# A change to a kernel

A Trainium2 kernel in Tile for eight cores. Each change is traced through the code before it is run; then its result is given, and at the end why.

## The inputs

From the reference program:

~~~python
kernel_name = 'mk_sandwich_d1_jaxref_r8_8b7ca4'
~~~

The reference program's inputs, by name, type and shape, before any split over the cores:

~~~text
L0_attn_x: bfloat16 [8, 512, 128]
L0_attn_w_qkv: bfloat16 [192, 128]
L0_attn_w_proj: bfloat16 [128, 128]
L0_attn_q_gain: bfloat16 [16]
L0_ffn_centroids: bfloat16 [8, 128]
L0_ffn_ln_g: bfloat16 [8, 128]
L0_ffn_ln_b: bfloat16 [8, 128]
L0_ffn_W1: bfloat16 [8, 128, 512]
L0_ffn_b1: bfloat16 [8, 512]
L0_ffn_W2: bfloat16 [8, 512, 128]
L0_ffn_b2: bfloat16 [8, 128]
~~~

## The kernel

This version passes the check below.

~~~python
import math
import numpy as np
from concourse import mybir
F32 = mybir.dt.float32
BF16 = mybir.dt.bfloat16
F16 = mybir.dt.float16
ALU = mybir.AluOpType
AF = mybir.ActivationFunctionType
AX = mybir.AxisListType
EPS32 = float(np.finfo(np.float32).eps)
LN_EPS = 1e-5
SHIFT = 8.0
SQ8 = math.sqrt(8.0)
CLIP_BF = 9.9837779998779297e-09
ACT_E = (2, 5)
def input_shard_spec():
    return {"L0_attn_x": (("core_a", "core_b", "hbm"), None, None)}
def _rope_tables():
    inv = (1.0 / np.float32(10000.0) ** (np.arange(0, 8, 2, dtype=np.float32) / np.float32(8))).astype(np.float32)
    fr = np.outer(np.arange(512, dtype=np.float32), inv).astype(np.float32)
    c, s = np.cos(fr), np.sin(fr)
    t = np.concatenate([c, c, s, -s], axis=1).astype(np.float32)
    return np.ascontiguousarray(t.reshape(4, 128, 16).transpose(1, 0, 2).reshape(128, 64))
def kernel(tc, ins, outs):
    nc = tc.nc
    x_d = ins["L0_attn_x"]
    wqkv_d, wproj_d, gain_d = ins["L0_attn_w_qkv"], ins["L0_attn_w_proj"], ins["L0_attn_q_gain"]
    cent_d, lng_d, lnb_d = ins["L0_ffn_centroids"], ins["L0_ffn_ln_g"], ins["L0_ffn_ln_b"]
    w1_d, b1_d, w2_d, b2_d = ins["L0_ffn_W1"], ins["L0_ffn_b1"], ins["L0_ffn_W2"], ins["L0_ffn_b2"]
    out = outs[0]
    rope_d = nc.inline_tensor(_rope_tables(), name="rope_tab")
    import contextlib
    with contextlib.ExitStack() as st:
        cp = st.enter_context(tc.sbuf_pool(name="const", bufs=1))
        wk = st.enter_context(tc.sbuf_pool(name="work", bufs=2))
        pp = st.enter_context(tc.sbuf_pool(name="probs", bufs=8))
        hp = st.enter_context(tc.sbuf_pool(name="hpool", bufs=4))
        ps_s = st.enter_context(tc.psum_pool(name="ps_s", bufs=3))
        ps_w = st.enter_context(tc.psum_pool(name="ps_w", bufs=4))
        ps_o = st.enter_context(tc.psum_pool(name="ps_o", bufs=1))
        def wtile(shape, dt, name):
            return ps_w.tile(shape, dt, tag="w", name=name)
        nc.scalar.preload_act_table_set("natural_log_exp_and_others")
        wq = cp.tile([96, 2, 128], BF16, name="wq")
        nc.sync.dma_start(out=wq[:], in_=wqkv_d[:, :].rearrange("(a p) d -> p a d", p=96))
        x_sb = cp.tile([128, 4, 128], BF16, name="x_sb")
        nc.scalar.dma_start(out=x_sb[:], in_=x_d[0, :, :].rearrange("(c p) d -> p c d", p=128))
        rope = cp.tile([128, 4, 16], F32, name="rope")
        nc.sync.dma_start(out=rope[:].rearrange("p c d -> p (c d)"), in_=rope_d[:, :])
        gain = cp.tile([128, 16], BF16, name="gain")
        nc.sync.dma_start(out=gain[:], in_=gain_d[:].partition_broadcast(128))
        w1 = cp.tile([128, 8, 512], BF16, name="w1")
        w2 = cp.tile([128, 8, 4, 128], BF16, name="w2")
        small = cp.tile([8, 7, 128], BF16, name="small")
        nc.sync.dma_start(out=small[:, 1, :], in_=lng_d[:, :])
        nc.sync.dma_start(out=w1[:, 0:4, :], in_=w1_d[0:4, :, :].rearrange("e d f -> d e f"))
        wp = cp.tile([128, 128], BF16, name="wp")
        nc.sync.dma_start(out=wp[:], in_=wproj_d[:, :])
        nc.sync.dma_start(out=w1[:, 4:8, :], in_=w1_d[4:8, :, :].rearrange("e d f -> d e f"))
        nc.sync.dma_start(out=small[:, 0, :], in_=cent_d[:, :])
        nc.sync.dma_start(out=small[:, 2, :], in_=lnb_d[:, :])
        nc.sync.dma_start(out=small[:, 3:7, :].rearrange("p a d -> p (a d)"), in_=b1_d[:, :])
        b2r = cp.tile([8, 128], BF16, name="b2r")
        nc.sync.dma_start(out=b2r[:], in_=b2_d[:, :])
        for hf in range(2):
            es = slice(hf * 4, hf * 4 + 4)
            nc.sync.dma_start(out=w2[:, es, :, :], in_=w2_d[es, :, :].rearrange("e (p j) d -> p e j d", j=4))
        onesf = cp.tile([128, 128], F16, name="onesf")
        nc.gpsimd.memset(onesf[:], 1.0)
        ident = cp.tile([128, 128], F16, name="ident")
        nc.gpsimd.affine_select(out=ident[:], in_=onesf[:], pattern=[[1, 128]], compare_op=ALU.is_equal,
                                fill=0.0, base=0, channel_multiplier=-1)
        identb = cp.tile([128, 128], BF16, name="identb")
        nc.gpsimd.tensor_copy(identb[:], ident[:])
        qkpad = cp.tile([128, 4, 5, 4, 32], F16, name="qkpad")
        nc.gpsimd.memset(qkpad[:, 0, :, :, :], 1.0)
        vaug = cp.tile([128, 4, 4, 9], F16, name="vaug")
        nc.gpsimd.memset(vaug[:], 1.0)
        nc.gpsimd.memset(qkpad[:, 1:4, :, :, :], 1.0)
        nhalf = cp.tile([128, 2], F32, name="nhalf")
        nc.gpsimd.memset(nhalf[:], -0.5)
        desc = cp.tile([128, 8], F32, name="desc")
        nc.gpsimd.iota(desc[:], pattern=[[-1, 8]], base=8, channel_multiplier=0, allow_small_or_imprecise_dtypes=True)
        def ternary(wv, np_, ng, name, dt):
            shp = [np_, ng, 64]
            ss = wk.tile([np_, ng], F32, name=name + "ss")
            nc.vector.tensor_reduce(out=ss[:], in_=wv, axis=AX.X, op=ALU.add, apply_absolute_value=True)
            sc = wk.tile([np_, ng], BF16, name=name + "sc")
            nc.vector.tensor_scalar(out=sc[:], in0=ss[:], scalar1=1.0 / 64, scalar2=CLIP_BF, op0=ALU.mult, op1=ALU.max)
            th = wk.tile([np_, ng], F32, name=name + "th")
            nc.vector.tensor_scalar(out=th[:], in0=sc[:], scalar1=0.5 + 2.0 ** -9, scalar2=None, op0=ALU.mult)
            thb = th[:].unsqueeze(2).to_broadcast(shp)
            a = wk.tile(shp, BF16, name=name + "a")
            b = wk.tile(shp, BF16, name=name + "b")
            nc.vector.scalar_tensor_tensor(out=a[:], in0=wv, scalar=1.0, in1=thb, op0=ALU.mult, op1=ALU.is_gt)
            nc.vector.scalar_tensor_tensor(out=b[:], in0=wv, scalar=-1.0, in1=thb, op0=ALU.mult, op1=ALU.is_gt)
            nc.vector.tensor_tensor(out=a[:], in0=a[:], in1=b[:], op=ALU.subtract)
            nc.vector.tensor_tensor(out=a[:], in0=a[:], in1=sc[:].unsqueeze(2).to_broadcast(shp), op=ALU.mult)
            nc.vector.tensor_tensor(out=b[:], in0=a[:], in1=wv, op=ALU.subtract)
            wt = wk.tile(shp, dt, name=name + "wt")
            nc.vector.tensor_tensor(out=wt[:], in0=wv, in1=b[:], op=ALU.add)
            return wt
        wqt = ternary(wq[:].rearrange("p a (g k) -> p (a g) k", k=64), 96, 4, "tq", BF16)
        wT = cp.tile([128, 352], BF16, name="wT")
        pt = wtile([128, 2, 96], BF16, "pt_wq")
        for a in range(2):
            nc.tensor.transpose(pt[:, a, :], wqt[:, 2 * a:2 * a + 2, :].rearrange("p g k -> p (g k)"), identb[:96, :96])
        ptf = pt[:].rearrange("p a k -> p (a k)")
        nc.vector.tensor_copy(wT[:, 0:160], ptf[:, 0:160])
        ph4 = ptf[:, 0:160].rearrange("p (h t d) -> p h t d", t=2, d=4)
        wsw = wT[:, 160:320].rearrange("p (h t d) -> p h t d", t=2, d=4)
        nc.scalar.copy(wsw[:, :, 0, :], ph4[:, :, 1, :])
        nc.vector.tensor_copy(wsw[:, :, 1, :], ph4[:, :, 0, :])
        nc.scalar.copy(wT[:, 320:352], ptf[:, 160:192])
        mv = cp.tile([128, 4, 2], F32, name="mv")
        for c in range(4):
            bs = wk.tile([128, 6], F32, name="bs")
            nc.vector.bn_stats(out=bs[:], in_=x_sb[:, c, :])
            nc.vector.bn_aggr(out=mv[:, c, :], in_=bs[:])
        vare = cp.tile([128, 4], F32, name="vare")
        nc.vector.tensor_scalar(out=vare[:], in0=mv[:, :, 1], scalar1=LN_EPS, scalar2=None, op0=ALU.add)
        rstd = cp.tile([128, 4], F32, name="rstd")
        nc.scalar.activation(rstd[:], vare[:], AF.Ln)
        nc.scalar.activation(rstd[:], rstd[:], AF.Exp, scale=-0.5)
        nmr = cp.tile([128, 4], F32, name="nmr")
        nc.vector.scalar_tensor_tensor(out=nmr[:], in0=mv[:, :, 0], scalar=-1.0, in1=rstd[:], op0=ALU.mult, op1=ALU.mult)
        epsc = cp.tile([128, 1], F32, name="epsc")
        nc.gpsimd.memset(epsc[:], EPS32)
        gb = cp.tile([128, 20], F32, name="gb")
        nc.gpsimd.memset(gb[:, 16:20], 1.0)
        nc.vector.tensor_scalar(out=gb[:, 0:16], in0=gain[:], scalar1=1.0 / SQ8, scalar2=None, op0=ALU.mult)
        aug = cp.tile([128, 16], F32, name="aug")
        nc.vector.scalar_tensor_tensor(out=aug[:], in0=gain[:], scalar=-1.0, in1=gain[:], op0=ALU.mult, op1=ALU.max)
        augs = cp.tile([128, 4, 4], F16, name="augs")
        nc.vector.tensor_scalar(out=augs[:], in0=aug[:].rearrange("p (r g) -> p g r", g=4), scalar1=-SQ8, scalar2=SHIFT, op0=ALU.mult, op1=ALU.add)
        for c in range(4):
            nc.gpsimd.tensor_copy(qkpad[:, c, 0:4, :, 8], augs[:])
        xl = cp.tile([128, 4, 128], F16, name="xl")
        xT = cp.tile([128, 4, 128], F16, name="xT")
        qkT = cp.tile([128, 5, 512], F16, name="qkT")
        for c in range(4):
            nc.scalar.activation(xl[:, c, :], x_sb[:, c, :], AF.Identity, scale=rstd[:, c:c + 1], bias=nmr[:, c:c + 1])
            px = wtile([128, 128], F16, "px")
            nc.tensor.transpose(px[:], xl[:, c, :], ident[:])
            nc.vector.tensor_copy(xT[:, c, :], px[:])
        def prep(c):
            pq = wtile([128, 352], F32, "pq")
            nc.tensor.matmul(pq[:], lhsT=xT[:, c, :], rhs=wT[:], start=True, stop=True)
            qk3 = pq[:, 0:160].rearrange("p (h d) -> p h d", d=8)
            qs3 = pq[:, 160:320].rearrange("p (h d) -> p h d", d=8)
            sq = wk.tile([128, 20, 8], F32, name="sq")
            nc.scalar.activation(sq[:], qk3, AF.Square)
            ssq = wk.tile([128, 20], F32, name="ssq")
            nc.vector.tensor_reduce(out=ssq[:], in_=sq[:], axis=AX.X, op=ALU.add)
            R = wk.tile([128, 20], F32, name="R")
            nc.scalar.activation(R[:], ssq[:], AF.Ln, scale=0.125, bias=epsc[:])
            nc.scalar.activation(R[:], R[:], AF.Exp, scale=-0.5)
            tA = wk.tile([128, 20, 8], F32, name="tA")
            tB = wk.tile([128, 20, 8], F32, name="tB")
            nc.vector.tensor_tensor(out=tA[:], in0=qk3, in1=rope[:, c, 0:8].unsqueeze(1).to_broadcast([128, 20, 8]), op=ALU.mult)
            nc.vector.tensor_tensor(out=tB[:], in0=qs3, in1=rope[:, c, 8:16].unsqueeze(1).to_broadcast([128, 20, 8]), op=ALU.mult)
            nc.vector.tensor_tensor(out=tA[:], in0=tA[:], in1=tB[:], op=ALU.add)
            nc.vector.tensor_tensor(out=R[:], in0=R[:], in1=gb[:], op=ALU.mult)
            nc.vector.tensor_tensor(out=qkpad[:, c, 0:4, :, 0:8].rearrange("p g r d -> p r g d"),
                                    in0=tA[:, 0:16, :].rearrange("p (r g) d -> p r g d", g=4),
                                    in1=R[:, 0:16].rearrange("p (r g) -> p r g", g=4).unsqueeze(3).to_broadcast([128, 4, 4, 8]), op=ALU.mult)
            nc.vector.tensor_tensor(out=qkpad[:, c, 4, :, 0:8], in0=tA[:, 16:20, :],
                                    in1=R[:, 16:20].unsqueeze(2).to_broadcast([128, 4, 8]), op=ALU.mult)
            nc.scalar.copy(vaug[:, c, :, 0:8], pq[:, 320:352].rearrange("p (h d) -> p h d", d=8))
            pk = wtile([128, 5, 128], F16, "pk")
            for g in range(5):
                nc.tensor.transpose(pk[:, g, :], qkpad[:, c, g, :, :].rearrange("p r d -> p (r d)"), ident[:])
            nc.vector.tensor_copy(qkT[:, :, c * 128:(c + 1) * 128], pk[:])
        def attn(c):
            po = ps_o.tile([128, 16, 9], F32, name="po")
            first = True
            for kb in range(c + 1):
                for r in range(4):
                    s = ps_s.tile([128, 4, 128], F32, tag="s", name="s")
                    nc.tensor.matmul(s[:], lhsT=qkT[32 * r:32 * r + 9, 4, kb * 128:(kb + 1) * 128],
                                     rhs=qkT[32 * r:32 * r + 9, 0:4, c * 128:(c + 1) * 128], start=True, stop=True)
                    P = pp.tile([128, 4, 128], F16, tag="P", name="P")
                    nc.scalar.activation(P[:], s[:], AF.Exp)
                    if kb == c:
                        nc.gpsimd.affine_select(out=P[:], in_=P[:], pattern=[[0, 4], [1, 128]], compare_op=ALU.is_ge,
                                                fill=0.0, base=0, channel_multiplier=-1)
                    for g in range(4):
                        h = 4 * r + g
                        nc.tensor.matmul(po[:, h, :], lhsT=P[:, g, :], rhs=vaug[:, kb, r, :],
                                         start=first, stop=(kb == c), skip_group_check=True)
                        first = False
            return po
        small_T = cp.tile([128, 7, 8], BF16, name="small_T")
        w1g = cp.tile([128, 8, 512], BF16, name="w1g")
        lngT = cp.tile([128, 8], F32, name="lngT")
        b1p = cp.tile([128, 8, 4], BF16, name="b1p")
        negb = cp.tile([128, 8, 4], F32, name="negb")
        wpT = cp.tile([128, 128], BF16, name="wpT")
        b2s = cp.tile([128, 128], BF16, name="b2s")
        esel = cp.tile([128, 8, 128], BF16, name="esel")
        b1rows = cp.tile([128, 128], BF16, name="b1rows")
        ind = cp.tile([128, len(ACT_E), 4, 128], BF16, name="ind")
        bm = cp.tile([128, 8, 4, 8], BF16, name="bm")
        dve_e = [e for e in range(8) if e not in ACT_E]
        def prep_moe_a():
            p1 = wtile([128, 8], BF16, "p_g")
            nc.tensor.transpose(p1[:], small[:, 1, :], identb[:8, :8])
            nc.vector.tensor_copy(lngT[:], p1[:])
            for e in range(8):
                eng = nc.gpsimd if e % 2 else nc.vector
                eng.tensor_scalar(out=w1g[:, e, :], in0=w1[:, e, :], scalar1=lngT[:, e:e + 1], scalar2=None, op0=ALU.mult)
            nc.gpsimd.memset(ind[:], 1.0)
            for i, e in enumerate(ACT_E):
                nc.gpsimd.affine_select(out=ind[:, i, :, :], in_=ind[:, i, :, :], pattern=[[-1, 4], [0, 128]], compare_op=ALU.is_equal,
                                        fill=0.0, base=-4 * e, channel_multiplier=1)
            nc.gpsimd.memset(esel[:], 1.0)
            nc.gpsimd.affine_select(out=esel[:], in_=esel[:], pattern=[[-1, 8], [0, 128]], compare_op=ALU.is_equal,
                                    fill=0.0, base=0, channel_multiplier=1)
            nc.gpsimd.memset(b1rows[:], 0.0)
            nc.gpsimd.memset(b2s[:], 0.0)
            nc.gpsimd.memset(bm[:], 0.0)
        def prep_moe_b():
            wpt = ternary(wp[:].rearrange("p (g k) -> p g k", k=64), 128, 2, "tp", BF16)
            p0 = wtile([128, 128], BF16, "p_wp")
            nc.tensor.transpose(p0[:], wpt[:].rearrange("p g k -> p (g k)"), identb[:])
            nc.vector.tensor_copy(wpT[:], p0[:])
            p1 = wtile([128, 7, 8], BF16, "p_sm")
            for i in (0, 2):
                nc.tensor.transpose(p1[:, i, :], small[:, i, :], identb[:8, :8])
            b1v = small[:, 3:7, :].rearrange("e a d -> e (a d)").rearrange("e (p j) -> e j p", j=4)
            for j in range(4):
                nc.tensor.transpose(p1[:, 3 + j, :], b1v[:, j, :], identb[:8, :8])
            nc.vector.tensor_copy(small_T[:, 0, :], p1[:, 0, :])
            nc.vector.tensor_copy(small_T[:, 2:7, :], p1[:, 2:7, :])
            p2 = wtile([128, 8, 4], F32, "p_b1")
            for e in range(8):
                for j in range(4):
                    nc.tensor.matmul(p2[:, e, j:j + 1], lhsT=w1[:, e, :].rearrange("p (f j) -> p j f", j=4)[:, j, :],
                                     rhs=small_T[:, 2, e:e + 1], start=True, stop=True)
            nc.vector.tensor_tensor(out=b1p[:], in0=p2[:], in1=small_T[:, 3:7, :].rearrange("p j e -> p e j"), op=ALU.add)
            nc.gpsimd.tensor_scalar(out=negb[:], in0=b1p[:], scalar1=-1.0, scalar2=None, op0=ALU.mult)
            p3 = wtile([32, 128], BF16, "p_b1r")
            nc.tensor.transpose(p3[:], b1p[:].rearrange("p e j -> p (e j)"), identb[:])
            nc.vector.tensor_copy(b1rows[0:32, :], p3[:])
            for e in dve_e:
                nc.gpsimd.tensor_copy(bm[:, e, :, e], b1p[:, e, :])
            p4 = wtile([8, 128], F32, "p_b2")
            n = 0
            for e in dve_e:
                for j in range(4):
                    n += 1
                    nc.tensor.matmul(p4[:], lhsT=bm[:, e, j, :], rhs=w2[:, e, j, :], start=(n == 1), stop=(n == 4 * len(dve_e)))
            nc.vector.tensor_tensor(out=b2s[0:8, :], in0=p4[:], in1=b2r[:], op=ALU.add)
        x1t = cp.tile([128, 4, 128], F32, name="x1t")
        ob = cp.tile([128, 4, 128], BF16, name="ob")
        def ln_stats(src, name):
            bs = wk.tile([128, 6], F32, name=name + "b")
            nc.vector.bn_stats(out=bs[:], in_=src)
            m = wk.tile([128, 2], F32, name=name + "m")
            nc.vector.bn_aggr(out=m[:], in_=bs[:])
            return m
        def rsq(out_, in_, n, act):
            if act:
                nc.scalar.activation(out_, in_, AF.Ln)
                nc.scalar.activation(out_, out_, AF.Exp, scale=-0.5)
            else:
                nc.gpsimd.tensor_tensor(out=out_, in0=in_, in1=nhalf[:, 0:n], op=ALU.pow)
        def fin(c, po):
            last = c == 3
            rs = wk.tile([128, 16], F32, name="rs")
            nc.vector.reciprocal(rs[:], po[:, :, 8])
            y = wk.tile([128, 16, 8], F16, name="y")
            nc.vector.tensor_tensor(out=y[:], in0=po[:, :, 0:8], in1=rs[:].unsqueeze(2).to_broadcast([128, 16, 8]), op=ALU.mult)
            yf = y[:].rearrange("p h d -> p (h d)")
            junk = wk.tile([128, 128], F16, name="junk")
            ysq = wk.tile([128, 1], F32, name="ysq")
            nc.scalar.activation(junk[:], yf, AF.Square, accum_out=ysq[:])
            eb = wk.tile([128, 1], F32, name="eb")
            nc.gpsimd.tensor_scalar(out=eb[:], in0=ysq[:], scalar1=LN_EPS / 128, scalar2=LN_EPS * EPS32, op0=ALU.mult, op1=ALU.add)
            pyT = wtile([128, 128], F16, "pyT")
            nc.tensor.transpose(pyT[:], yf, ident[:])
            yT = wk.tile([128, 128], F16, name="yT")
            nc.vector.tensor_copy(yT[:], pyT[:])
            pa = wtile([128, 128], F32, "pa")
            nc.tensor.matmul(pa[:], lhsT=yT[:], rhs=wpT[:], start=True, stop=True)
            m = ln_stats(pa[:], "la")
            va = wk.tile([128, 1], F32, name="va")
            nc.vector.tensor_tensor(out=va[:], in0=m[:, 1:2], in1=eb[:], op=ALU.add)
            r = wk.tile([128, 1], F32, name="ra")
            rsq(r[:], va[:], 1, last)
            t = wk.tile([128, 128], F32, name="ta")
            nc.vector.tensor_scalar(out=t[:], in0=pa[:], scalar1=m[:, 0:1], scalar2=r[:], op0=ALU.subtract, op1=ALU.mult)
            x1 = x1t[:, c, :]
            nc.vector.tensor_tensor(out=x1, in0=t[:], in1=x_sb[:, c, :], op=ALU.add)
            m2 = ln_stats(x1, "lb")
            ve = wk.tile([128, 2], F32, name="ve")
            nc.vector.tensor_scalar(out=ve[:, 0:1], in0=m2[:, 1:2], scalar1=1.0 + LN_EPS, scalar2=LN_EPS * LN_EPS, op0=ALU.mult, op1=ALU.add)
            nc.gpsimd.tensor_scalar(out=ve[:, 1:2], in0=m2[:, 1:2], scalar1=LN_EPS, scalar2=None, op0=ALU.add)
            r2 = wk.tile([128, 2], F32, name="r2")
            rsq(r2[:, 0:1], ve[:, 0:1], 1, last)
            rsq(r2[:, 1:2], ve[:, 1:2], 1, last)
            zz = wk.tile([128, 128], F16, name="zz")
            nc.vector.tensor_scalar(out=zz[:], in0=x1, scalar1=m2[:, 0:1], scalar2=r2[:, 0:1], op0=ALU.subtract, op1=ALU.mult)
            z = wk.tile([128, 128], F32, name="z")
            nc.gpsimd.tensor_scalar(out=z[:], in0=x1, scalar1=m2[:, 0:1], scalar2=r2[:, 1:2], op0=ALU.subtract, op1=ALU.mult)
            pz = wtile([128, 128], F16, "pz")
            nc.tensor.transpose(pz[:], zz[:], ident[:])
            zT = wk.tile([128, 128], F16, name="zT")
            nc.vector.tensor_copy(zT[:], pz[:])
            pl = wtile([128, 8], F32, "pl")
            nc.tensor.matmul(pl[:], lhsT=zT[:], rhs=small_T[:, 0, :], start=True, stop=True)
            mx = wk.tile([128, 2], F32, name="mx")
            nc.vector.tensor_reduce(out=mx[:, 0:1], in_=pl[:], axis=AX.X, op=ALU.max)
            eq = wk.tile([128, 8], F32, name="eq")
            nc.vector.scalar_tensor_tensor(out=eq[:], in0=pl[:], scalar=mx[:, 0:1], in1=desc[:], op0=ALU.is_equal, op1=ALU.mult)
            nc.vector.tensor_reduce(out=mx[:, 1:2], in_=eq[:], axis=AX.X, op=ALU.max)
            oh = wk.tile([128, 8], F32, name="oh")
            nc.vector.tensor_scalar(out=oh[:], in0=eq[:], scalar1=mx[:, 1:2], scalar2=None, op0=ALU.is_equal)
            return zT, oh, z
        def moe(c, zT, oh, z):
            last = c == 3
            acc = wk.tile([128, 128], F32, name="acc")
            hs = {}
            def up(e):
                ph = wtile([128, 4, 128], F32, "ph")
                on_act = e in ACT_E
                if on_act:
                    nc.tensor.matmul(ph[:], lhsT=b1rows[:], rhs=ind[:, ACT_E.index(e), :, :], start=True, stop=False, skip_group_check=True)
                w1v = w1g[:, e, :].rearrange("p (f j) -> p j f", j=4)
                for j in range(4):
                    nc.tensor.matmul(ph[:, j, :], lhsT=w1v[:, j, :], rhs=zT[:], start=not on_act, stop=True, skip_group_check=True)
                h = hp.tile([128, 4, 128], BF16, name="h")
                if on_act:
                    nc.scalar.activation(h[:], ph[:], AF.Relu)
                else:
                    nc.vector.tensor_tensor(out=h[:], in0=ph[:], in1=negb[:, e, :].unsqueeze(2).to_broadcast([128, 4, 128]), op=ALU.max)
                hs[e] = h
            def down(e):
                h = hs[e]
                py = wtile([128, 128], F32, "py")
                nc.tensor.matmul(py[:], lhsT=esel[:, e, :], rhs=b2s[:], start=True, stop=False)
                for j in range(4):
                    nc.tensor.matmul(py[:], lhsT=h[:, j, :], rhs=w2[:, e, j, :], start=False, stop=(j == 3))
                nc.vector.scalar_tensor_tensor(out=acc[:], in0=py[:], scalar=oh[:, e:e + 1], in1=(z if e == 0 else acc)[:], op0=ALU.mult, op1=ALU.add)
            up(0)
            for e in range(8):
                if e < 7:
                    up(e + 1)
                down(e)
            m = ln_stats(acc[:], "lo")
            v = wk.tile([128, 1], F32, name="vo")
            nc.vector.tensor_scalar(out=v[:], in0=m[:, 1:2], scalar1=LN_EPS, scalar2=None, op0=ALU.add)
            rsq(v[:], v[:], 1, last)
            t = wk.tile([128, 128], F32, name="to")
            nc.vector.tensor_scalar(out=t[:], in0=acc[:], scalar1=m[:, 0:1], scalar2=v[:], op0=ALU.subtract, op1=ALU.mult)
            (nc.vector if last else nc.gpsimd).tensor_tensor(out=ob[:, c, :], in0=t[:], in1=x1t[:, c, :], op=ALU.add)
        pos = []
        prep(0)
        pos.append(attn(0))
        prep(1)
        pos.append(attn(1))
        prep_moe_a()
        prep_moe_b()
        prep(2)
        pos.append(attn(2))
        prep(3)
        pos.append(attn(3))
        for c in range(4):
            moe(c, *fin(c, pos[c]))
        every = cp.tile([128, 8, 512], BF16, name="every")
        with tc.collective(replica_groups=[list(range(8))], shared_outs=[every[:]], sems=1) as cc:
            (recv,) = cc.sems
            inc = cc.remote_dma_broadcast_einops(every[:], ob[:].rearrange("p c d -> p (c d)"), remote_sem=recv, repeat="R p f -> S p R f")
            cc.wait_inc(recv, inc, acquire=[every[:]])
        for c in range(4):
            nc.sync.dma_start(out=out[:, c * 128:(c + 1) * 128, :].rearrange("b p d -> p b d"),
                              in_=every[:].rearrange("p b (c d) -> p b c d", c=4)[:, :, c, :])
~~~

## The check

Each version is built for the chip and then run in the instruction-level simulator with its race detector on. The run must end, and the outputs must be finite and agree with the reference within bounds. A version can fail by a data race, a semaphore race, a deadlock, NaN or inf, wrong values, a read of memory that it has not written, or a refusal by the build. The simulator fills memory that was never written with NaN and refuses most reads of bytes that still belong to an earlier tile. Tile gives a tile its slot at its first write; tiles of one tag take their slots in the order in which the code first writes them, while other ready work may be reordered; a deadlock over slots is found when the kernel is built.

## Change 1, to the kernel above

~~~diff
--- before.py
+++ after.py
@@ -1,3 +1,4 @@
+import contextlib
 import math
 import numpy as np
 from concourse import mybir
@@ -12,7 +13,8 @@
 SHIFT = 8.0
 SQ8 = math.sqrt(8.0)
 CLIP_BF = 9.9837779998779297e-09
-ACT_E = (2, 5)
+BIG = 1.0e30
+ACT_E = ((3, 6), (3, 6), (1, 3, 5, 7), (1, 3, 5, 7))
 def input_shard_spec():
     return {"L0_attn_x": (("core_a", "core_b", "hbm"), None, None)}
 def _rope_tables():
@@ -29,58 +31,71 @@
     w1_d, b1_d, w2_d, b2_d = ins["L0_ffn_W1"], ins["L0_ffn_b1"], ins["L0_ffn_W2"], ins["L0_ffn_b2"]
     out = outs[0]
     rope_d = nc.inline_tensor(_rope_tables(), name="rope_tab")
-    import contextlib
     with contextlib.ExitStack() as st:
+        st.enter_context(tc.block(name="main", schedule_with_timeline_sim=True))
         cp = st.enter_context(tc.sbuf_pool(name="const", bufs=1))
         wk = st.enter_context(tc.sbuf_pool(name="work", bufs=2))
-        pp = st.enter_context(tc.sbuf_pool(name="probs", bufs=8))
+        pp = st.enter_context(tc.sbuf_pool(name="probs", bufs=10))
         hp = st.enter_context(tc.sbuf_pool(name="hpool", bufs=4))
-        ps_s = st.enter_context(tc.psum_pool(name="ps_s", bufs=3))
-        ps_w = st.enter_context(tc.psum_pool(name="ps_w", bufs=4))
+        ps_s = st.enter_context(tc.psum_pool(name="ps_s", bufs=2))
+        ps_w = st.enter_context(tc.psum_pool(name="ps_w", bufs=2))
+        ps_h = st.enter_context(tc.psum_pool(name="ps_h", bufs=2))
         ps_o = st.enter_context(tc.psum_pool(name="ps_o", bufs=1))
+        ps_y = st.enter_context(tc.psum_pool(name="ps_y", bufs=1))
         def wtile(shape, dt, name):
             return ps_w.tile(shape, dt, tag="w", name=name)
         nc.scalar.preload_act_table_set("natural_log_exp_and_others")
         wq = cp.tile([96, 2, 128], BF16, name="wq")
         nc.sync.dma_start(out=wq[:], in_=wqkv_d[:, :].rearrange("(a p) d -> p a d", p=96))
         x_sb = cp.tile([128, 4, 128], BF16, name="x_sb")
-        nc.scalar.dma_start(out=x_sb[:], in_=x_d[0, :, :].rearrange("(c p) d -> p c d", p=128))
+        nc.gpsimd.dma_start(out=x_sb[:], in_=x_d[0, :, :].rearrange("(c p) d -> p c d", p=128))
         rope = cp.tile([128, 4, 16], F32, name="rope")
         nc.sync.dma_start(out=rope[:].rearrange("p c d -> p (c d)"), in_=rope_d[:, :])
         gain = cp.tile([128, 16], BF16, name="gain")
         nc.sync.dma_start(out=gain[:], in_=gain_d[:].partition_broadcast(128))
+        wp = cp.tile([128, 128], BF16, name="wp")
+        nc.sync.dma_start(out=wp[:], in_=wproj_d[:, :])
+        small = cp.tile([8, 3, 128], BF16, name="small")
+        nc.sync.dma_start(out=small[:, 1, :], in_=lng_d[:, :])
+        nc.sync.dma_start(out=small[:, 2, :], in_=lnb_d[:, :])
+        nc.sync.dma_start(out=small[:, 0, :], in_=cent_d[:, :])
         w1 = cp.tile([128, 8, 512], BF16, name="w1")
         w2 = cp.tile([128, 8, 4, 128], BF16, name="w2")
-        small = cp.tile([8, 7, 128], BF16, name="small")
-        nc.sync.dma_start(out=small[:, 1, :], in_=lng_d[:, :])
-        nc.sync.dma_start(out=w1[:, 0:4, :], in_=w1_d[0:4, :, :].rearrange("e d f -> d e f"))
-        wp = cp.tile([128, 128], BF16, name="wp")
-        nc.sync.dma_start(out=wp[:], in_=wproj_d[:, :])
-        nc.sync.dma_start(out=w1[:, 4:8, :], in_=w1_d[4:8, :, :].rearrange("e d f -> d e f"))
-        nc.sync.dma_start(out=small[:, 0, :], in_=cent_d[:, :])
-        nc.sync.dma_start(out=small[:, 2, :], in_=lnb_d[:, :])
-        nc.sync.dma_start(out=small[:, 3:7, :].rearrange("p a d -> p (a d)"), in_=b1_d[:, :])
-        b2r = cp.tile([8, 128], BF16, name="b2r")
-        nc.sync.dma_start(out=b2r[:], in_=b2_d[:, :])
+        for hf in range(2):
+            nc.sync.dma_start(out=w1[:, hf * 4:hf * 4 + 4, :], in_=w1_d[hf * 4:hf * 4 + 4, :, :].rearrange("e d f -> d e f"))
+        b1r = cp.tile([8, 512], BF16, name="b1r")
+        nc.sync.dma_start(out=b1r[:], in_=b1_d[:, :])
+        b2p = cp.tile([128, 128], BF16, name="b2p")
+        nc.gpsimd.memset(b2p[:], 0.0)
+        nc.sync.dma_start(out=b2p[0:8, :], in_=b2_d[:, :])
         for hf in range(2):
             es = slice(hf * 4, hf * 4 + 4)
             nc.sync.dma_start(out=w2[:, es, :, :], in_=w2_d[es, :, :].rearrange("e (p j) d -> p e j d", j=4))
         onesf = cp.tile([128, 128], F16, name="onesf")
-        nc.gpsimd.memset(onesf[:], 1.0)
+        nc.vector.memset(onesf[:], 1.0)
+        qkpad = cp.tile([128, 4, 5, 4, 32], F16, name="qkpad")
+        nc.vector.memset(qkpad[:], 1.0)
+        L4 = cp.tile([128, 8, 512], BF16, name="L4")
+        nc.vector.memset(L4[:], 0.0)
+        ohTp = cp.tile([128, 4, 128], BF16, name="ohTp")
+        nc.vector.memset(ohTp[:], 0.0)
         ident = cp.tile([128, 128], F16, name="ident")
         nc.gpsimd.affine_select(out=ident[:], in_=onesf[:], pattern=[[1, 128]], compare_op=ALU.is_equal,
                                 fill=0.0, base=0, channel_multiplier=-1)
         identb = cp.tile([128, 128], BF16, name="identb")
         nc.gpsimd.tensor_copy(identb[:], ident[:])
-        qkpad = cp.tile([128, 4, 5, 4, 32], F16, name="qkpad")
-        nc.gpsimd.memset(qkpad[:, 0, :, :, :], 1.0)
         vaug = cp.tile([128, 4, 4, 9], F16, name="vaug")
         nc.gpsimd.memset(vaug[:], 1.0)
-        nc.gpsimd.memset(qkpad[:, 1:4, :, :, :], 1.0)
+        epsc = cp.tile([128, 1], F32, name="epsc")
+        nc.gpsimd.memset(epsc[:], EPS32)
         nhalf = cp.tile([128, 2], F32, name="nhalf")
         nc.gpsimd.memset(nhalf[:], -0.5)
         desc = cp.tile([128, 8], F32, name="desc")
         nc.gpsimd.iota(desc[:], pattern=[[-1, 8]], base=8, channel_multiplier=0, allow_small_or_imprecise_dtypes=True)
+        lnbx = cp.tile([128, 8 * 9], BF16, name="lnbx")
+        nc.gpsimd.memset(lnbx[:], 0.0)
+        gb = cp.tile([128, 20], F32, name="gb")
+        nc.gpsimd.memset(gb[:, 16:20], 1.0)
         def ternary(wv, np_, ng, name, dt):
             shp = [np_, ng, 64]
             ss = wk.tile([np_, ng], F32, name=name + "ss")
@@ -109,9 +124,9 @@
         nc.vector.tensor_copy(wT[:, 0:160], ptf[:, 0:160])
         ph4 = ptf[:, 0:160].rearrange("p (h t d) -> p h t d", t=2, d=4)
         wsw = wT[:, 160:320].rearrange("p (h t d) -> p h t d", t=2, d=4)
-        nc.scalar.copy(wsw[:, :, 0, :], ph4[:, :, 1, :])
+        nc.vector.tensor_copy(wsw[:, :, 0, :], ph4[:, :, 1, :])
         nc.vector.tensor_copy(wsw[:, :, 1, :], ph4[:, :, 0, :])
-        nc.scalar.copy(wT[:, 320:352], ptf[:, 160:192])
+        nc.vector.tensor_copy(wT[:, 320:352], ptf[:, 160:192])
         mv = cp.tile([128, 4, 2], F32, name="mv")
         for c in range(4):
             bs = wk.tile([128, 6], F32, name="bs")
@@ -124,10 +139,6 @@
         nc.scalar.activation(rstd[:], rstd[:], AF.Exp, scale=-0.5)
         nmr = cp.tile([128, 4], F32, name="nmr")
         nc.vector.scalar_tensor_tensor(out=nmr[:], in0=mv[:, :, 0], scalar=-1.0, in1=rstd[:], op0=ALU.mult, op1=ALU.mult)
-        epsc = cp.tile([128, 1], F32, name="epsc")
-        nc.gpsimd.memset(epsc[:], EPS32)
-        gb = cp.tile([128, 20], F32, name="gb")
-        nc.gpsimd.memset(gb[:, 16:20], 1.0)
         nc.vector.tensor_scalar(out=gb[:, 0:16], in0=gain[:], scalar1=1.0 / SQ8, scalar2=None, op0=ALU.mult)
         aug = cp.tile([128, 16], F32, name="aug")
         nc.vector.scalar_tensor_tensor(out=aug[:], in0=gain[:], scalar=-1.0, in1=gain[:], op0=ALU.mult, op1=ALU.max)
@@ -138,26 +149,25 @@
         xl = cp.tile([128, 4, 128], F16, name="xl")
         xT = cp.tile([128, 4, 128], F16, name="xT")
         qkT = cp.tile([128, 5, 512], F16, name="qkT")
-        for c in range(4):
+        def prep(c):
             nc.scalar.activation(xl[:, c, :], x_sb[:, c, :], AF.Identity, scale=rstd[:, c:c + 1], bias=nmr[:, c:c + 1])
             px = wtile([128, 128], F16, "px")
             nc.tensor.transpose(px[:], xl[:, c, :], ident[:])
             nc.vector.tensor_copy(xT[:, c, :], px[:])
-        def prep(c):
             pq = wtile([128, 352], F32, "pq")
             nc.tensor.matmul(pq[:], lhsT=xT[:, c, :], rhs=wT[:], start=True, stop=True)
             qk3 = pq[:, 0:160].rearrange("p (h d) -> p h d", d=8)
             qs3 = pq[:, 160:320].rearrange("p (h d) -> p h d", d=8)
             sq = wk.tile([128, 20, 8], F32, name="sq")
             nc.scalar.activation(sq[:], qk3, AF.Square)
+            tA = wk.tile([128, 20, 8], F32, name="tA")
+            tB = wk.tile([128, 20, 8], F32, name="tB")
+            nc.vector.tensor_tensor(out=tA[:], in0=qk3, in1=rope[:, c, 0:8].unsqueeze(1).to_broadcast([128, 20, 8]), op=ALU.mult)
             ssq = wk.tile([128, 20], F32, name="ssq")
             nc.vector.tensor_reduce(out=ssq[:], in_=sq[:], axis=AX.X, op=ALU.add)
             R = wk.tile([128, 20], F32, name="R")
             nc.scalar.activation(R[:], ssq[:], AF.Ln, scale=0.125, bias=epsc[:])
             nc.scalar.activation(R[:], R[:], AF.Exp, scale=-0.5)
-            tA = wk.tile([128, 20, 8], F32, name="tA")
-            tB = wk.tile([128, 20, 8], F32, name="tB")
-            nc.vector.tensor_tensor(out=tA[:], in0=qk3, in1=rope[:, c, 0:8].unsqueeze(1).to_broadcast([128, 20, 8]), op=ALU.mult)
             nc.vector.tensor_tensor(out=tB[:], in0=qs3, in1=rope[:, c, 8:16].unsqueeze(1).to_broadcast([128, 20, 8]), op=ALU.mult)
             nc.vector.tensor_tensor(out=tA[:], in0=tA[:], in1=tB[:], op=ALU.add)
             nc.vector.tensor_tensor(out=R[:], in0=R[:], in1=gb[:], op=ALU.mult)
@@ -173,86 +183,63 @@
             nc.vector.tensor_copy(qkT[:, :, c * 128:(c + 1) * 128], pk[:])
         def attn(c):
             po = ps_o.tile([128, 16, 9], F32, name="po")
+            units = [(kb, r) for kb in [c] + list(range(c)) for r in range(4)]
+            Ps = {}
             first = True
-            for kb in range(c + 1):
-                for r in range(4):
-                    s = ps_s.tile([128, 4, 128], F32, tag="s", name="s")
-                    nc.tensor.matmul(s[:], lhsT=qkT[32 * r:32 * r + 9, 4, kb * 128:(kb + 1) * 128],
-                                     rhs=qkT[32 * r:32 * r + 9, 0:4, c * 128:(c + 1) * 128], start=True, stop=True)
-                    P = pp.tile([128, 4, 128], F16, tag="P", name="P")
-                    nc.scalar.activation(P[:], s[:], AF.Exp)
-                    if kb == c:
-                        nc.gpsimd.affine_select(out=P[:], in_=P[:], pattern=[[0, 4], [1, 128]], compare_op=ALU.is_ge,
-                                                fill=0.0, base=0, channel_multiplier=-1)
-                    for g in range(4):
-                        h = 4 * r + g
-                        nc.tensor.matmul(po[:, h, :], lhsT=P[:, g, :], rhs=vaug[:, kb, r, :],
-                                         start=first, stop=(kb == c), skip_group_check=True)
-                        first = False
+            for kb, r in units:
+                s = ps_s.tile([128, 4, 128], F32, tag="s", name="s")
+                nc.tensor.matmul(s[:], lhsT=qkT[32 * r:32 * r + 9, 4, kb * 128:(kb + 1) * 128],
+                                 rhs=qkT[32 * r:32 * r + 9, 0:4, c * 128:(c + 1) * 128], start=True, stop=True)
+                P = pp.tile([128, 4, 128], F16, tag="P", name="P")
+                nc.scalar.activation(P[:], s[:], AF.Exp)
+                if kb == c:
+                    nc.gpsimd.affine_select(out=P[:], in_=P[:], pattern=[[0, 4], [1, 128]], compare_op=ALU.is_ge,
+                                            fill=0.0, base=0, channel_multiplier=-1)
+                Ps[kb, r] = P
+            order = units[4:] + units[:4] if c else units
+            n = 0
+            for kb, r in order:
+                for g in range(4):
+                    h = 4 * r + g
+                    nc.tensor.matmul(po[:, h, :], lhsT=Ps[kb, r][:, g, :], rhs=vaug[:, kb, r, :],
+                                     start=first, stop=(kb == order[-1][0]), skip_group_check=True)
+                    first = False
             return po
-        small_T = cp.tile([128, 7, 8], BF16, name="small_T")
+        small_T = cp.tile([128, 3, 8], BF16, name="small_T")
         w1g = cp.tile([128, 8, 512], BF16, name="w1g")
         lngT = cp.tile([128, 8], F32, name="lngT")
-        b1p = cp.tile([128, 8, 4], BF16, name="b1p")
-        negb = cp.tile([128, 8, 4], F32, name="negb")
-        wpT = cp.tile([128, 128], BF16, name="wpT")
-        b2s = cp.tile([128, 128], BF16, name="b2s")
-        esel = cp.tile([128, 8, 128], BF16, name="esel")
-        b1rows = cp.tile([128, 128], BF16, name="b1rows")
-        ind = cp.tile([128, len(ACT_E), 4, 128], BF16, name="ind")
-        bm = cp.tile([128, 8, 4, 8], BF16, name="bm")
-        dve_e = [e for e in range(8) if e not in ACT_E]
-        def prep_moe_a():
-            p1 = wtile([128, 8], BF16, "p_g")
-            nc.tensor.transpose(p1[:], small[:, 1, :], identb[:8, :8])
-            nc.vector.tensor_copy(lngT[:], p1[:])
+        wpT = cp.tile([128, 128], F16, name="wpT")
+        b1f = cp.tile([8, 512], BF16, name="b1f")
+        def prep_proj():
+            wpt = ternary(wp[:].rearrange("p (g k) -> p g k", k=64), 128, 2, "tp", BF16)
+            p0 = wtile([128, 128], BF16, "p_wp")
+            nc.tensor.transpose(p0[:], wpt[:].rearrange("p g k -> p (g k)"), identb[:])
+            sm = wk.tile([128, 2], F32, name="wpm")
+            nc.vector.tensor_reduce(out=sm[:, 0:1], in_=p0[:], axis=AX.X, op=ALU.add)
+            nc.vector.tensor_scalar(out=sm[:, 1:2], in0=sm[:, 0:1], scalar1=-1.0 / 128, scalar2=None, op0=ALU.mult)
+            nc.vector.tensor_scalar(out=wpT[:], in0=p0[:], scalar1=sm[:, 1:2], scalar2=None, op0=ALU.add)
+        def prep_small():
+            p1 = wtile([128, 3, 8], BF16, "p_g")
+            for i in range(3):
+                nc.tensor.transpose(p1[:, i, :], small[:, i, :], identb[:8, :8])
+            nc.vector.tensor_copy(small_T[:], p1[:])
+            nc.vector.tensor_copy(lngT[:], small_T[:, 1, :])
+            nc.gpsimd.tensor_copy(lnbx[:].rearrange("p (e x) -> p e x", x=9)[:, :, 0], small_T[:, 2, :])
+        def prep_moe():
             for e in range(8):
                 eng = nc.gpsimd if e % 2 else nc.vector
                 eng.tensor_scalar(out=w1g[:, e, :], in0=w1[:, e, :], scalar1=lngT[:, e:e + 1], scalar2=None, op0=ALU.mult)
-            nc.gpsimd.memset(ind[:], 1.0)
-            for i, e in enumerate(ACT_E):
-                nc.gpsimd.affine_select(out=ind[:, i, :, :], in_=ind[:, i, :, :], pattern=[[-1, 4], [0, 128]], compare_op=ALU.is_equal,
-                                        fill=0.0, base=-4 * e, channel_multiplier=1)
-            nc.gpsimd.memset(esel[:], 1.0)
-            nc.gpsimd.affine_select(out=esel[:], in_=esel[:], pattern=[[-1, 8], [0, 128]], compare_op=ALU.is_equal,
-                                    fill=0.0, base=0, channel_multiplier=1)
-            nc.gpsimd.memset(b1rows[:], 0.0)
-            nc.gpsimd.memset(b2s[:], 0.0)
-            nc.gpsimd.memset(bm[:], 0.0)
-        def prep_moe_b():
-            wpt = ternary(wp[:].rearrange("p (g k) -> p g k", k=64), 128, 2, "tp", BF16)
-            p0 = wtile([128, 128], BF16, "p_wp")
-            nc.tensor.transpose(p0[:], wpt[:].rearrange("p g k -> p (g k)"), identb[:])
-            nc.vector.tensor_copy(wpT[:], p0[:])
-            p1 = wtile([128, 7, 8], BF16, "p_sm")
-            for i in (0, 2):
-                nc.tensor.transpose(p1[:, i, :], small[:, i, :], identb[:8, :8])
-            b1v = small[:, 3:7, :].rearrange("e a d -> e (a d)").rearrange("e (p j) -> e j p", j=4)
-            for j in range(4):
-                nc.tensor.transpose(p1[:, 3 + j, :], b1v[:, j, :], identb[:8, :8])
-            nc.vector.tensor_copy(small_T[:, 0, :], p1[:, 0, :])
-            nc.vector.tensor_copy(small_T[:, 2:7, :], p1[:, 2:7, :])
-            p2 = wtile([128, 8, 4], F32, "p_b1")
+            p2 = wtile([8, 512], F32, "p_b1")
+            lx = lnbx[:, 0:64].rearrange("p (e x) -> p e x", x=8)
             for e in range(8):
-                for j in range(4):
-                    nc.tensor.matmul(p2[:, e, j:j + 1], lhsT=w1[:, e, :].rearrange("p (f j) -> p j f", j=4)[:, j, :],
-                                     rhs=small_T[:, 2, e:e + 1], start=True, stop=True)
-            nc.vector.tensor_tensor(out=b1p[:], in0=p2[:], in1=small_T[:, 3:7, :].rearrange("p j e -> p e j"), op=ALU.add)
-            nc.gpsimd.tensor_scalar(out=negb[:], in0=b1p[:], scalar1=-1.0, scalar2=None, op0=ALU.mult)
-            p3 = wtile([32, 128], BF16, "p_b1r")
-            nc.tensor.transpose(p3[:], b1p[:].rearrange("p e j -> p (e j)"), identb[:])
-            nc.vector.tensor_copy(b1rows[0:32, :], p3[:])
-            for e in dve_e:
-                nc.gpsimd.tensor_copy(bm[:, e, :, e], b1p[:, e, :])
-            p4 = wtile([8, 128], F32, "p_b2")
-            n = 0
-            for e in dve_e:
-                for j in range(4):
-                    n += 1
-                    nc.tensor.matmul(p4[:], lhsT=bm[:, e, j, :], rhs=w2[:, e, j, :], start=(n == 1), stop=(n == 4 * len(dve_e)))
-            nc.vector.tensor_tensor(out=b2s[0:8, :], in0=p4[:], in1=b2r[:], op=ALU.add)
+                nc.tensor.matmul(p2[:], lhsT=lx[:, e, :], rhs=w1[:, e, :], start=(e == 0), stop=(e == 7))
+            nc.vector.tensor_tensor(out=b1f[:], in0=p2[:], in1=b1r[:], op=ALU.add)
+            for q in range(4):
+                nc.gpsimd.affine_select(out=L4[0:8, 2 * q:2 * q + 2, :], in_=b1f[:].unsqueeze(1).to_broadcast([8, 2, 512]),
+                                        pattern=[[-1, 2], [0, 512]], compare_op=ALU.is_equal,
+                                        fill=-BIG, base=-2 * q, channel_multiplier=1)
         x1t = cp.tile([128, 4, 128], F32, name="x1t")
-        ob = cp.tile([128, 4, 128], BF16, name="ob")
+        r2t = cp.tile([128, 4, 2], F32, name="r2t")
         def ln_stats(src, name):
             bs = wk.tile([128, 6], F32, name=name + "b")
             nc.vector.bn_stats(out=bs[:], in_=src)
@@ -288,21 +275,16 @@
             nc.vector.tensor_tensor(out=va[:], in0=m[:, 1:2], in1=eb[:], op=ALU.add)
             r = wk.tile([128, 1], F32, name="ra")
             rsq(r[:], va[:], 1, last)
-            t = wk.tile([128, 128], F32, name="ta")
-            nc.vector.tensor_scalar(out=t[:], in0=pa[:], scalar1=m[:, 0:1], scalar2=r[:], op0=ALU.subtract, op1=ALU.mult)
             x1 = x1t[:, c, :]
-            nc.vector.tensor_tensor(out=x1, in0=t[:], in1=x_sb[:, c, :], op=ALU.add)
+            nc.vector.scalar_tensor_tensor(out=x1, in0=pa[:], scalar=r[:], in1=x_sb[:, c, :], op0=ALU.mult, op1=ALU.add)
             m2 = ln_stats(x1, "lb")
             ve = wk.tile([128, 2], F32, name="ve")
             nc.vector.tensor_scalar(out=ve[:, 0:1], in0=m2[:, 1:2], scalar1=1.0 + LN_EPS, scalar2=LN_EPS * LN_EPS, op0=ALU.mult, op1=ALU.add)
-            nc.gpsimd.tensor_scalar(out=ve[:, 1:2], in0=m2[:, 1:2], scalar1=LN_EPS, scalar2=None, op0=ALU.add)
-            r2 = wk.tile([128, 2], F32, name="r2")
-            rsq(r2[:, 0:1], ve[:, 0:1], 1, last)
-            rsq(r2[:, 1:2], ve[:, 1:2], 1, last)
+            nc.vector.tensor_scalar(out=ve[:, 1:2], in0=m2[:, 1:2], scalar1=LN_EPS, scalar2=None, op0=ALU.add)
+            r2 = r2t[:, c, :]
+            rsq(r2, ve[:], 2, last)
             zz = wk.tile([128, 128], F16, name="zz")
             nc.vector.tensor_scalar(out=zz[:], in0=x1, scalar1=m2[:, 0:1], scalar2=r2[:, 0:1], op0=ALU.subtract, op1=ALU.mult)
-            z = wk.tile([128, 128], F32, name="z")
-            nc.gpsimd.tensor_scalar(out=z[:], in0=x1, scalar1=m2[:, 0:1], scalar2=r2[:, 1:2], op0=ALU.subtract, op1=ALU.mult)
             pz = wtile([128, 128], F16, "pz")
             nc.tensor.transpose(pz[:], zz[:], ident[:])
             zT = wk.tile([128, 128], F16, name="zT")
@@ -314,64 +296,74 @@
             eq = wk.tile([128, 8], F32, name="eq")
             nc.vector.scalar_tensor_tensor(out=eq[:], in0=pl[:], scalar=mx[:, 0:1], in1=desc[:], op0=ALU.is_equal, op1=ALU.mult)
             nc.vector.tensor_reduce(out=mx[:, 1:2], in_=eq[:], axis=AX.X, op=ALU.max)
-            oh = wk.tile([128, 8], F32, name="oh")
+            oh = wk.tile([128, 8], BF16, name="oh")
             nc.vector.tensor_scalar(out=oh[:], in0=eq[:], scalar1=mx[:, 1:2], scalar2=None, op0=ALU.is_equal)
-            return zT, oh, z
-        def moe(c, zT, oh, z):
+            poh = wtile([8, 128], BF16, "poh")
+            nc.tensor.transpose(poh[:], oh[:], identb[:])
+            nc.vector.tensor_copy(ohTp[0:8, c, :], poh[:])
+            return zT
+        obs = [cp.tile([128, 128], BF16, name=f"ob{c}") for c in range(4)]
+        def moe(c, zT):
             last = c == 3
-            acc = wk.tile([128, 128], F32, name="acc")
+            py = ps_y.tile([128, 128], F32, name="py")
+            oT = ohTp[:, c, :]
             hs = {}
             def up(e):
-                ph = wtile([128, 4, 128], F32, "ph")
-                on_act = e in ACT_E
-                if on_act:
-                    nc.tensor.matmul(ph[:], lhsT=b1rows[:], rhs=ind[:, ACT_E.index(e), :, :], start=True, stop=False, skip_group_check=True)
+                ph = ps_h.tile([128, 4, 128], F32, tag="ph", name="ph")
                 w1v = w1g[:, e, :].rearrange("p (f j) -> p j f", j=4)
+                lv = L4[:, e, :].rearrange("p (f j) -> p j f", j=4)
                 for j in range(4):
-                    nc.tensor.matmul(ph[:, j, :], lhsT=w1v[:, j, :], rhs=zT[:], start=not on_act, stop=True, skip_group_check=True)
+                    nc.tensor.matmul(ph[:, j, :], lhsT=w1v[:, j, :], rhs=zT[:], start=(j == 0), stop=False, skip_group_check=True)
+                for j in range(4):
+                    nc.tensor.matmul(ph[:, j, :], lhsT=lv[:, j, :], rhs=oT, start=False, stop=True, skip_group_check=True)
                 h = hp.tile([128, 4, 128], BF16, name="h")
-                if on_act:
+                if e in ACT_E[c]:
                     nc.scalar.activation(h[:], ph[:], AF.Relu)
                 else:
-                    nc.vector.tensor_tensor(out=h[:], in0=ph[:], in1=negb[:, e, :].unsqueeze(2).to_broadcast([128, 4, 128]), op=ALU.max)
+                    nc.vector.tensor_scalar(out=h[:], in0=ph[:], scalar1=0.0, scalar2=None, op0=ALU.max)
                 hs[e] = h
             def down(e):
-                h = hs[e]
-                py = wtile([128, 128], F32, "py")
-                nc.tensor.matmul(py[:], lhsT=esel[:, e, :], rhs=b2s[:], start=True, stop=False)
                 for j in range(4):
-                    nc.tensor.matmul(py[:], lhsT=h[:, j, :], rhs=w2[:, e, j, :], start=False, stop=(j == 3))
-                nc.vector.scalar_tensor_tensor(out=acc[:], in0=py[:], scalar=oh[:, e:e + 1], in1=(z if e == 0 else acc)[:], op0=ALU.mult, op1=ALU.add)
+                    nc.tensor.matmul(py[:], lhsT=hs[e][:, j, :], rhs=w2[:, e, j, :], start=False, stop=(e == 7 and j == 3))
             up(0)
+            nc.tensor.matmul(py[:], lhsT=oT, rhs=b2p[:], start=True, stop=False)
             for e in range(8):
                 if e < 7:
                     up(e + 1)
                 down(e)
+            acc = wk.tile([128, 128], F32, name="acc")
+            nc.vector.scalar_tensor_tensor(out=acc[:], in0=x1t[:, c, :], scalar=r2t[:, c, 1:2], in1=py[:], op0=ALU.mult, op1=ALU.add)
             m = ln_stats(acc[:], "lo")
             v = wk.tile([128, 1], F32, name="vo")
             nc.vector.tensor_scalar(out=v[:], in0=m[:, 1:2], scalar1=LN_EPS, scalar2=None, op0=ALU.add)
             rsq(v[:], v[:], 1, last)
             t = wk.tile([128, 128], F32, name="to")
             nc.vector.tensor_scalar(out=t[:], in0=acc[:], scalar1=m[:, 0:1], scalar2=v[:], op0=ALU.subtract, op1=ALU.mult)
-            (nc.vector if last else nc.gpsimd).tensor_tensor(out=ob[:, c, :], in0=t[:], in1=x1t[:, c, :], op=ALU.add)
-        pos = []
+            (nc.vector if last else nc.gpsimd).tensor_tensor(out=obs[c][:], in0=t[:], in1=x1t[:, c, :], op=ALU.add)
+        zs = {}
         prep(0)
-        pos.append(attn(0))
+        po = attn(0)
         prep(1)
-        pos.append(attn(1))
-        prep_moe_a()
-        prep_moe_b()
+        prep_proj()
+        prep_small()
+        zs[0] = fin(0, po)
+        po = attn(1)
         prep(2)
-        pos.append(attn(2))
+        prep_moe()
+        zs[1] = fin(1, po)
+        po = attn(2)
         prep(3)
-        pos.append(attn(3))
+        moe(0, zs[0])
+        zs[2] = fin(2, po)
+        po = attn(3)
+        moe(1, zs[1])
+        zs[3] = fin(3, po)
+        moe(2, zs[2])
+        moe(3, zs[3])
+        every = [cp.tile([128, 8, 128], BF16, name=f"every{c}") for c in range(4)]
+        with tc.collective(replica_groups=[list(range(8))], shared_outs=[t[:] for t in every], sems=4) as cc:
+            for c in range(4):
+                inc = cc.remote_dma_broadcast_einops(every[c][:], obs[c][:], remote_sem=cc.sems[c], repeat="R p f -> S p R f")
+                cc.wait_inc(cc.sems[c], inc, acquire=[every[c][:]])
         for c in range(4):
-            moe(c, *fin(c, pos[c]))
-        every = cp.tile([128, 8, 512], BF16, name="every")
-        with tc.collective(replica_groups=[list(range(8))], shared_outs=[every[:]], sems=1) as cc:
-            (recv,) = cc.sems
-            inc = cc.remote_dma_broadcast_einops(every[:], ob[:].rearrange("p c d -> p (c d)"), remote_sem=recv, repeat="R p f -> S p R f")
-            cc.wait_inc(recv, inc, acquire=[every[:]])
-        for c in range(4):
-            nc.sync.dma_start(out=out[:, c * 128:(c + 1) * 128, :].rearrange("b p d -> p b d"),
-                              in_=every[:].rearrange("p b (c d) -> p b c d", c=4)[:, :, c, :])
+            nc.sync.dma_start(out=out[:, c * 128:(c + 1) * 128, :].rearrange("b p d -> p b d"), in_=every[c][:])
~~~

### Trace

1. Hunks in order.
 - `ACT_E` becomes four tuples indexed by chunk, and `BIG = 1.0e30` is new.
 - `tc.block(... schedule_with_timeline_sim=True)` wraps the body.
 - Pools: probs 8→10, `ps_s` 3→2, `ps_w` 4→2, new `ps_h` 2 and `ps_y` 1.
 - Loads: `x_sb` moves to the gpsimd queue, `small` shrinks to [8,3,128], `b1r` and `b2p` are new.
 - Constants: `L4`, `ohTp`, `lnbx` are new; `qkpad` and `onesf` memsets move to VectorE.
 - `wT` copies all go to VectorE; the `px` transpose moves into `prep`.
 - `attn` splits into a score loop and a `po` loop with rotated order.
 - `prep_proj` centres `wpT` (F16); `prep_small` and `prep_moe` replace the bias code.
 - `fin` drops two mean subtractions, writes `r2t`, and transposes `oh`.
 - `moe` accumulates in one `py`; chunks are interleaved at the end; there are four `ob`, `every` and semaphores.

2. PSUM banks: 2 + 2 + 2 + 1 + 1 = 8. The largest tiles, `s`, `ph` and `p2`, are 512 fp32 = 2048 bytes, one bank each. `pq` takes 1408 bytes, `pk` 1280, `po` 576. The eight banks are exactly used.

3. Can the ten `P` slots deadlock? In `attn(3)` `units` has 16 entries, with diagonal units 0–3 first and `order = units[4:] + units[:4]`. Units 0–9 fill ten slots, and unit 10 needs one. If slots went strictly round, unit 10 would wait for unit 0, which is read only after unit 15. Slots, however, come from a pool of free ones at first write. The `po` matmuls of unit 4 need only `P` 4, `vaug` and the `po` slot, so they may run before the later score work, and they free a slot for unit 10. Units 5–9 likewise free slots for 11–15. Four slots stay pinned and six rotate, then 0–3 are read. Unit 10's score tile waits in one of the two `s` slots, which blocks no `po` matmul. In `attn(2)`, 12 units need only two recycled slots. `attn(1)` has eight and never fills the pool.

4. Does `po` accumulate correctly in rotated order? `first` is true for one matmul, the first of `order`. Its `start` clears the written bits of the whole bank on all four quadrants, as the PSUM page of the Trainium skill says. Each other head's first write has its bit clear and overwrites, later ones add. Masked `P` is produced by `affine_select` in place before its read, a tracked dependency. The single `po` slot: `fin(0)` precedes `attn(1)` in the code, `fin(1)` precedes `attn(2)`, `fin(2)` precedes `attn(3)`.

5. Do two `ps_w` slots suffice? In `prep`, `px` is released by the `xT` copy, `pq` lives until the `vaug` copy, and `pk` takes the other slot. In `fin`, `pyT`, `pa`, `pz`, `pl`, `poh` follow one another; `pa` ends at the `x1` instruction, before `pz`. No `w` tile's last read depends on a later `w` tile, so no cycle arises.

6. `zT` has two slots. `fin(0)` and `fin(1)` take them; `moe(0)` precedes `fin(2)` and `moe(1)` precedes `fin(3)`, so each slot is freed by earlier code. `oh` now dies inside `fin`. `r2t`, `x1t` and `ohTp` are indexed by `c` in const storage, so nothing is overwritten.

7. Is `lx` the diagonal it must be? `lnbx` is 72 wide with values at 9e. `lx = lnbx[:, 0:64]` with x=8 puts 9e at (e, e): e=0 at 0, e=3 at 27=8·3+3, e=7 at 63=8·7+7. No other 9e' lies in row e. Hence `p2` row e is lnb_e·w1_e over [8,512], accumulated from `start=(e == 0)`. `b1f` adds `b1r` in the same natural column order; `lv` splits it as `(f j)`, the split `w1v` uses.

8. `L4` masks: for q, value p − 2q − i equals zero only at p = 2q+i, so row e of slice e keeps the bias and the other seven rows hold −1e30. Check e=5: q=2, i=1, p=5. Rows 8–127 are zero by the memset, as are those of `ohTp`, so K=128 reads only written bytes. One-hot times `L4` yields the bias for the chosen expert and about −1e30 otherwise; both are finite in bf16 and fp32, 0·(−1e30) is zero, and the maximum or Relu gives 0. Can inf arise? Only one term is nonzero per token, so no.

9. `ph` flags: j=0 has `start=True` and clears the bank, j=1–3 overwrite their own columns, then the four `lv` matmuls add. If j=1 ran before j=0 its bits would be lost; matmuls complete in program order and the tile's writes are kept in order by tracking. `py` sits alone in `ps_y`: `oT`×`b2p` starts it, 32 down matmuls add. The `ph` starts hit other banks and leave its bits alone.

10. The dropped means. `wpT` is the transposed weight minus its mean over the output columns, so `pa` has mean about zero and `pa*r + x` equals the former normalised sum. The variance is unchanged. In `moe`, `acc = x1*r2 + py` omits a per-token constant; the final `tensor_scalar` subtracts `m[:, 0:1]`, which removes it. The F16 rounding of centred weights is of the order of that already in `y`; a routing tie could flip only within that margin.

11. Operands. `scalar_tensor_tensor` in `x1` and `acc` has one PSUM tensor each. GpSimd touches `b1f`, `small_T`, `lnbx`, `ve`: all SBUF. The transposes of `oh` and `small` are BF16 in and out, with even runs of 128 and 8. `tensor_reduce` into `sm` is F32. `rsq(r2, ve[:], 2, last)` meets `nhalf[:, 0:2]`, both of width 2. The `b2p` memset and its DMA touch the same tile and are ordered by dependency tracking. The step-0 broadcast into `affine_select` is a source pattern only.

12. Collective: each `every[c]` [128,8,128] matches `obs[c]` [128,128] under the same einops string, with semaphore c and its own returned `inc`. No two broadcasts share a semaphore, so one cannot meet another's wait. Final DMAs read `every[c]`, acquired by its own `wait_inc`. `tc.block`'s body is not shown, and nothing printed shows it changes dependencies.

13. Space: the 8 KiB items `w1`, `w2`, `w1g`, `L4` and all `every` give 40 KiB, probs 10 KiB, `qkpad` and `qkT` 10 KiB; this is far below 208 KiB.

14. Weighing: no fault was followed to a failure. The riskiest access is the reuse of `P` slots at unit 10 of `attn(3)`; `order = units[4:] + units[:4]` closes it, since unit 4's reads release a slot without unit 10. Residual doubt lies in the unseen scheduling option and routing margins. The forecast is that it should pass.

Verdict before the run: it passes the check (chance of passing: 77 in 100).

### Result

The version passed the check.

## Why change 1 passed

A near version read memory that it had not written, or went out of bounds:

~~~text
concourse.bass_interp.WorkerFailure: Worker process crashed during simulation: 1 (exit code 1), 2 (exit code 1), 3 (exit code 1), 4 (exit code 1), 5 (exit code 1), 6 (exit code 1), 7 (exit code 1), 8 (exit code 1)
Worker 1 raised RuntimeError: Attempt to read data for sbuf tensor small_T_227 (id: 48) accessed memory that's uninitialized
(The other workers' errors are in this exception's `raised`, and on stderr.)
~~~

From that version to this one:

~~~diff
--- before.py
+++ after.py
@@ -219,5 +219,5 @@
             nc.vector.tensor_scalar(out=sm[:, 1:2], in0=sm[:, 0:1], scalar1=-1.0 / 128, scalar2=None, op0=ALU.mult)
             nc.vector.tensor_scalar(out=wpT[:], in0=p0[:], scalar1=sm[:, 1:2], scalar2=None, op0=ALU.add)
-        def prep_moe():
+        def prep_small():
             p1 = wtile([128, 3, 8], BF16, "p_g")
             for i in range(3):
@@ -226,4 +226,5 @@
             nc.vector.tensor_copy(lngT[:], small_T[:, 1, :])
             nc.gpsimd.tensor_copy(lnbx[:].rearrange("p (e x) -> p e x", x=9)[:, :, 0], small_T[:, 2, :])
+        def prep_moe():
             for e in range(8):
                 eng = nc.gpsimd if e % 2 else nc.vector
@@ -345,4 +346,5 @@
         prep(1)
         prep_proj()
+        prep_small()
         zs[0] = fin(0, po)
         po = attn(1)
~~~

The place that the near version broke is the first read of `small_T`. `fin(0, po)` runs `nc.tensor.matmul(pl[:], lhsT=zT[:], rhs=small_T[:, 0, :], ...)`, and `nc.vector.tensor_copy(small_T[:], p1[:])` is its only writer. This version calls `prep_small()` before `zs[0] = fin(0, po)`, so the write stands before the read in the code and Tile can order the pair.

In the near version that copy was inside `prep_moe()`, called after `prep(2)` and so after `fin(0, po)`. At the read nothing had been written. The simulator fails such a read: "small_T_227 ... accessed memory that's uninitialized". The message names the tile, not the instruction; by the code the reader can only be the `pl` matmul, since the other `small_T` readers, the `lngT` and `lnbx` copies, follow the writer in the same function.

The rule comes from Tile's tracking by tile access history together with the message: a read placed before every write has no producer to wait for.

The older kernel has the same `pl` read. There `prep_moe_b()` wrote `small_T[:, 0, :]` before the loop that called any `fin`. Of the other data `fin(0)` needs, `wpT` comes from `prep_proj()`, also earlier. The wide weights may stay in `prep_moe()`, because `moe(0, zs[0])` is their first reader.

The trace in hindsight. The forecast was right. The decisive check is missing, though: no step compares the first read of `small_T` with its writer. Step 1 says `prep_small` exists and step 11 names `small_T` as an SBUF operand, but neither places the call against `fin(0)`. Step 14 instead ranks the `P` slots of `attn(3)` as riskiest, and the near run shows the order of `prep_small()` was the live hazard. The pass settles, for the simulator, the doubts on slots, masks and routing margins. Steps 12 and 14 leave open the unseen `schedule_with_timeline_sim=True`; the pass shows only that this build ran cleanly with it. Nothing here was run on a chip.

To carry over. When a change interleaves stages that used to run after all the preparation, list for each early consumer call every tile it reads and confirm that the call writing that tile stands before it in the code.
